# A change to a kernel

A Trainium2 kernel in raw Bass. Each change is traced through the code before it is run; then its result is given, and at the end why.

## The inputs

From the reference program:

~~~python
kernel_name = 'mk_seq_postln_d4_jaxref_r8_2ce64b'
~~~

The reference program's inputs, by name, type and shape:

~~~text
L0_attn_query: float32 [1, 2048, 128]
L0_attn_Wq: float32 [128, 128]
L0_attn_bq: float32 [128]
L0_attn_Wk: float32 [128, 128]
L0_attn_bk: float32 [128]
L0_attn_Wv: float32 [128, 128]
L0_attn_bv: float32 [128]
L0_attn_Wo: float32 [128, 128]
L0_attn_bo: float32 [128]
L0_ffn_router_w: float32 [8, 128]
L0_ffn_router_b: float32 [8]
L0_ffn_w1: float32 [8, 1024, 128]
L0_ffn_b1: float32 [8, 1024]
L0_ffn_w2: float32 [8, 128, 512]
L0_ffn_b2: float32 [8, 128]
L1_attn_Wq: float32 [128, 128]
L1_attn_bq: float32 [128]
L1_attn_Wk: float32 [128, 128]
L1_attn_bk: float32 [128]
L1_attn_Wv: float32 [128, 128]
L1_attn_bv: float32 [128]
L1_attn_Wo: float32 [128, 128]
L1_attn_bo: float32 [128]
L1_attn_decay_param: float32 []
L1_ffn_w1_w: float32 [512, 128]
L1_ffn_w1_s: float32 [512]
L1_ffn_w2_w: float32 [512, 128]
L1_ffn_w2_s: float32 [512]
L1_ffn_h1_w: float32 [512, 512]
L1_ffn_h1_s: float32 [512]
L1_ffn_h2_w: float32 [512, 512]
L1_ffn_h2_s: float32 [512]
L1_ffn_w3_w: float32 [128, 512]
L1_ffn_w3_s: float32 [128]
L2_attn_W_in: float32 [128, 256]
L2_attn_conv_x_w: float32 [4, 1, 128]
L2_attn_conv_x_b: float32 [128]
L2_attn_conv_z_w: float32 [4, 1, 128]
L2_attn_conv_z_b: float32 [128]
L2_attn_W_xdbl: float32 [128, 96]
L2_attn_W_dt: float32 [64, 128]
L2_attn_inv_dt: float32 [128]
L2_attn_D: float32 [128]
L2_attn_W_out: float32 [256, 128]
L2_attn_b_out: float32 [128]
L2_ffn_wqkv: float32 [2, 128, 1536]
L2_ffn_q_scale: float32 [2, 64]
L2_ffn_k_scale: float32 [2, 64]
L2_ffn_wo: float32 [2, 512, 128]
L2_ffn_ln_g: float32 [2, 128]
L2_ffn_ln_b: float32 [2, 128]
L2_ffn_w1: float32 [2, 128, 682]
L2_ffn_b1: float32 [2, 682]
L2_ffn_w2: float32 [2, 341, 128]
L2_ffn_b2: float32 [2, 128]
L3_attn_scaling: float32 [64]
L3_attn_qkv_w: float32 [1536, 128]
L3_attn_qkv_b: float32 [1536]
L3_attn_o_w: float32 [128, 1024]
L3_attn_o_b: float32 [128]
L3_ffn_w1_w: float32 [512, 128]
L3_ffn_w1_s: float32 [512]
L3_ffn_w2_w: float32 [512, 128]
L3_ffn_w2_s: float32 [512]
L3_ffn_h1_w: float32 [512, 512]
L3_ffn_h1_s: float32 [512]
L3_ffn_h2_w: float32 [512, 512]
L3_ffn_h2_s: float32 [512]
L3_ffn_w3_w: float32 [128, 512]
L3_ffn_w3_s: float32 [128]
~~~

## The kernel

This version passes the check below. Parts that the changes do not touch are left out, as marked.

~~~python
from contextlib import ExitStack
import numpy as np
import concourse.bass as bass
from concourse import mybir
F32 = mybir.dt.float32
BF16 = mybir.dt.bfloat16
F16 = mybir.dt.float16
I32 = mybir.dt.int32
U32 = mybir.dt.uint32
ALU = mybir.AluOpType
ACT = mybir.ActivationFunctionType
AX = mybir.AxisListType
T, P, NT, NB = 2048, 128, 16, 4
# ... lines 14 to 16 left out
SPEC = [
    ("ident", 128), ("bmask", 128), ("hmask", 16), ("sin", 16), ("cos", 16), ("ones", 128),
    ("b0", 384), ("bo0", 128), ("rb", 8), ("iota8", 8), ("mb1", 64), ("mb2", 8),
# ... lines 20 to 38 left out
        self.sem, self.base = sem, base
# ... lines 40 to 61 left out
        self.PS = ctx.enter_context(nc.psum_tensor("PS", [P, 8, 512], F32))
# ... lines 63 to 65 left out
    def counter(self, name, n):
        if name not in self.sems:
            if self.retired:
                self.sems[name], self.raised[name] = self.retired.pop()
            else:
                self.sems[name], self.raised[name] = self.ctx.enter_context(self.nc.semaphore("s_" + name)), 0
        base = self.raised[name]
        self.raised[name] = base + n
        return Signal(self.sems[name], base)
# ... lines 75 to 77 left out
    def c(self, name, a=0, b=None, p0=0, p1=P):
        o, w = OFF[name]
        return self.CB[p0:p1, o + a:o + (w if b is None else b)]
# ... lines 81 to 86 left out
    def bank(self, b, n=512, p0=0, p1=P):
# ... lines 88 to 96 left out
class Loads:
# ... lines 98 to 119 left out
    def sp_taps(self, e, after_l1):
        e.wait_ge(*after_l1.end(4))
        e.dma_start(self.k.W2[:, 0:1024], self.k.A["cw"].broadcast_to([P, 1024])).then_inc(self.cw.sem, 16)
# ... lines 123 to 138 left out
class Transpose:
# ... lines 140 to 159 left out
    def act(self, e):
        k = self.k
        for b in (1, 3):
            e.wait_ge(*self.done(b + 1))
            e.activation(k.XT[:, b * 512:(b + 1) * 512], k.bank(self.banks[1]), ACT.Copy).then_inc(self.odd.sem)
# ... lines 165 to 169 left out
class ShiftedTranspose:
# ... lines 171 to 178 left out
    def pe(self, e):
        k = self.k
        for b in range(NB):
            if self.rows:
                self.rows(e, b)
            if b >= 2:
                self.ready(e, b - 2)
            for j in range(4):
                i = e.transpose(k.PS[:, b % 2, j * 128:(j + 1) * 128], k.X[:, 4 * b + j, :], k.eye)
            i.then_inc(self.done.sem)
    def act(self, e):
        k = self.k
        for b in range(NB):
            e.wait_ge(*self.done(b + 1))
            e.activation(k.XT[64:128, b * 512 + 1:(b + 1) * 512 + 1], k.bank(b % 2, p0=64), ACT.Copy).then_inc(self.upper.sem)
    def dve(self, e):
        k = self.k
        for b in range(NB):
            e.wait_ge(*self.done(b + 1))
            e.tensor_copy(k.XT[0:64, b * 512:(b + 1) * 512], k.bank(b % 2, p1=64)).then_inc(self.lower.sem)
def rsqrt(k, e, o, v, n, slot, step, at):
    a, b = k.NR[:, 0, slot:slot + n], k.NR[:, 1, slot:slot + n]
    e.wait_ge(*step(at))
    e.tensor_single_scalar(a.bitcast(I32), v.bitcast(I32), 1, ALU.logical_shift_right).then_inc(step.sem)
    e.wait_ge(*step(at + 1))
    e.tensor_scalar(o.bitcast(I32), a.bitcast(I32), -1.0, 1597463007.0, ALU.mult, ALU.add).then_inc(step.sem)
    for r in range(3):
        e.wait_ge(*step(at + 2 + 3 * r))
        e.tensor_tensor(a, o, o, ALU.mult).then_inc(step.sem)
        e.wait_ge(*step(at + 3 + 3 * r))
        e.scalar_tensor_tensor(out=b, in0=a, scalar=-0.5, in1=v, op0=ALU.mult, op1=ALU.mult).then_inc(step.sem)
        e.wait_ge(*step(at + 4 + 3 * r))
        e.scalar_tensor_tensor(out=o, in0=b, scalar=1.5, in1=o, op0=ALU.add, op1=ALU.mult).then_inc(step.sem)
    return at + 11
class LayerNorm:
    STEPS = 13
    def __init__(self, k):
        self.k = k
        self.added = k.counter("ln_added", NB)
        self.stats = k.counter("ln_stats", 8 * NB)
        self.step = k.counter("ln_steps", self.STEPS)
        self.even = k.counter("x_even_rows", 8)
        self.odd = k.counter("x_odd_rows", 8)
    def rows(self, e, b):
        e.wait_ge(*self.even(2 * (b + 1)))
        e.wait_ge(*self.odd(2 * (b + 1)))
    def dve(self, e, b, src):
        self.dve_add(e, b, src)
        self.dve_stats(e, b)
    def dve_add(self, e, b, src):
        xs = self.k.X[:, 4 * b:4 * b + 4, :]
        e.tensor_tensor(xs, src, xs, ALU.add).then_inc(self.added.sem)
    def dve_stats(self, e, b, part=0, parts=1):
        k, n = self.k, 4 // parts
        xs = k.X[:, 4 * b:4 * b + 4, :]
        e.wait_ge(*self.added(b + 1))
        for j in range(n * part, n * part + n):
            e.bn_stats(k.ST[:, b, j, :], xs[:, j, :]).then_inc(self.stats.sem)
        e.wait_ge(*self.stats(8 * b + 2 * n * part + n))
        for j in range(n * part, n * part + n):
            e.bn_aggr(k.MV[:, b, j, :], k.ST[:, b, j, :]).then_inc(self.stats.sem)
    def dve_scale(self, e):
        k = self.k
        var, rs, off = self.scales()
        e.wait_ge(*self.stats(8 * NB))
        e.tensor_scalar(four4(var), k.MV[:, :, :, 1], 1e-5, None, ALU.add).then_inc(self.step.sem)
        at = rsqrt(k, e, rs, var, 16, 0, self.step, 1)
        e.wait_ge(*self.step(at))
        e.scalar_tensor_tensor(out=four4(off), in0=k.MV[:, :, :, 0], scalar=-1.0, in1=four4(rs), op0=ALU.mult, op1=ALU.mult).then_inc(self.step.sem)
        for t in range(0, NT, 2):
            e.tensor_scalar(k.X[:, t, :], k.X[:, t, :], k.MV[:, t // 4, t % 4, 0:1], rs[:, t:t + 1], ALU.subtract, ALU.mult).then_inc(self.even.sem)
    def act_scale(self, e):
        k = self.k
        var, rs, off = self.scales()
        e.wait_ge(*self.step(self.STEPS))
        for t in range(1, NT, 2):
            e.activation(k.X[:, t, :], k.X[:, t, :], ACT.Identity, scale=rs[:, t:t + 1], bias=off[:, t:t + 1]).then_inc(self.odd.sem)
    def scales(self):
        nr = self.k.NR
        return nr[:, 2, 0:16], nr[:, 2, 16:32], nr[:, 2, 32:48]
# ... lines 259 to 265 stand in the diff
        wk = k.wk
        self.wqkv, self.wo = k.W2[:, 0:384], k.W2[:, 384:512]
        tiles = lambda ap: ap.rearrange("p (t f) -> p t f", t=NT)
        self.Q, self.K, self.V = tiles(wk(0, 2048)), tiles(wk(2048, 2048)), tiles(wk(4096, NT * 129))
        o = 4096 + NT * 129
        self.TMP = [wk(o + i * 512, 512) for i in range(2)]
        o += 1024
        self.K4 = [four(wk(o + i * 512, 512)) for i in range(2)]
        o += 1024
        self.R = four(wk(o, 576))
        o += 576
        self.QT, self.CQT = wk(o, 2048), wk(o + 2048, 2048)
        o += 4096
        self.NUM = [wk(o + i * 288, 288) for i in range(3)]
        o += 864
        self.AO = tiles(wk(o, 2048))
        o += 2048
        self.SM = [wk(o + i * 64, 64) for i in range(2)]
        self.AT = self.QT
        self.xt = Transpose(k, self.x_loaded)
# ... lines 286 to 305 stand in the diff
        self.out = k.counter("l0_out", 4)
        self.ln = LayerNorm(k)
    def x_loaded(self, e, b):
        if not b:
            e.wait_ge(*self.ld.cb(16))
            e.wait_ge(*self.ld.x(16))
    def pe(self, e):
        k, PS = self.k, self.k.PS
        self.xt.pe(e)
        e.wait_ge(*self.ld.w2(16))
        def project(t):
            if t % 4 == 0:
                self.xt.ready(e, t // 4)
# ... lines 319 to 325 stand in the diff
        e.wait_ge(*self.ones(1))
        for t in range(NT + 1):
            if t + 3 < NT:
                project(t + 3)
# ... lines 330 to 336 stand in the diff
        for b in range(NB):
            if b >= 2:
                e.wait_ge(*self.qt(b - 1))
            else:
                e.wait_ge(*self.norm(64))
# ... lines 342 to 348 stand in the diff
                e.wait_ge(*self.cqt(t // 4 + 1))
            for br, src in enumerate((self.QT, self.CQT)):
                n = 2 * t + br
                if n >= 4:
                    e.wait_ge(*self.cosine(n - 3))
                e.matmul(k.bank(2 + n % 4, 288), src[:, t * 128:(t + 1) * 128], self.R[:, 2 * br:2 * br + 2, :], start=True, stop=True).then_inc(self.num.sem)
        for b in range(NB):
            if b >= 2:
                e.wait_ge(*self.at(b - 1))
            for j in range(4):
                e.wait_ge(*self.ao(4 * b + j + 1))
                i = e.transpose(PS[:, b % 2, j * 128:(j + 1) * 128], self.AO[:, 4 * b + j, :], k.eye)
            i.then_inc(self.aotr.sem)
        for b in range(NB):
            e.wait_ge(*self.at(b + 1))
            if b >= 2:
                e.wait_ge(*self.ln.added(b - 1))
            for j in range(4):
                t = 4 * b + j
                i = e.matmul(PS[:, 6 + b % 2, j * 128:(j + 1) * 128], self.AT[:, t * 128:(t + 1) * 128], self.wo, start=True, stop=True)
            i.then_inc(self.out.sem)
    def act(self, e):
        k, PS, c = self.k, self.k.PS, self.k.c
        self.xt.act(e)
# ... lines 373 to 379 stand in the diff
                kb, sn, cs = self.K4[u % 2], c("sin", u, u + 1), c("cos", u, u + 1)
                if u >= 2:
                    e.wait_ge(*self.kv(u - 1))
                e.wait_ge(*self.norm(4 * u + self.KN))
                e.activation(kb[:, 0, :], self.K[:, u, :], ACT.Copy, scale=sn)
                e.activation(kb[:, 1, :], self.K[:, u, :], ACT.Copy, scale=cs)
                e.wait_ge(*self.comp(u + 1))
                e.activation(kb[:, 3, :], kb[:, 2, :], ACT.Copy, scale=cs)
                e.activation(kb[:, 2, :], kb[:, 2, :], ACT.Copy, scale=sn).then_inc(self.scaled.sem)
        for b in range(NB):
            e.wait_ge(*self.qtr(b + 1))
            e.activation(self.QT[:, b * 512:(b + 1) * 512], k.bank(b % 2), ACT.Copy).then_inc(self.qt.sem)
        for t in range(NT):
            nb = self.NUM[t % 3]
            if t >= 3:
                e.wait_ge(*self.ao(t - 2))
            for i in range(2):
                n = 2 * t + i
                e.wait_ge(*self.num(n + 1))
                e.activation(nb[:, 144 * i:144 * i + 144], PS[:, 2 + n % 4, 0:144], ACT.Copy, scale=c("sin", t, t + 1)).then_inc(self.sine.sem)
        for b in range(NB):
            e.wait_ge(*self.aotr(b + 1))
            e.activation(self.AT[:, b * 512:(b + 1) * 512], k.bank(b % 2), ACT.Copy).then_inc(self.at.sem)
    def dve(self, e):
        k, PS, c = self.k, self.k.PS, self.k.c
        self.xt.dve(e)
        for t in range(NT + 1):
            u = t - 1
            if t < NT:
                bk, sm = (2, 3, 0, 1)[t % 4], self.SM[t % 2]
                qk = self.TMP[t % 2][:, 0:256]
                g = qk.rearrange("p (g d) -> p g d", d=8)
                if t >= 2:
                    e.wait_ge(*self.norm(4 * (t - 2) + self.QN))
                e.wait_ge(*self.proj(t + 1))
                e.tensor_tensor(qk, PS[:, bk, 0:256], c("b0", 0, 256), ALU.add).then_inc(self.soft.sem)
            if t:
                sv, gv = self.SM[u % 2][:, 32:64], self.TMP[u % 2][:, 0:256].rearrange("p (g d) -> p g d", d=8)
# ... lines 418 to 442 stand in the diff
            e.tensor_scalar(self.CQT[:, s_], self.QT[:, s_], -1.0, 1.0, ALU.mult, ALU.add).then_inc(self.cqt.sem)
        for t in range(NT + 1):
            if t < NT:
                nb = self.NUM[t % 3]
                for i in range(2):
                    n, half = 2 * t + i, nb[:, 144 * i:144 * i + 144]
                    e.wait_ge(*self.sine(n + 1))
                    e.scalar_tensor_tensor(out=half, in0=PS[:, 2 + n % 4, 144:288], scalar=c("cos", t, t + 1), in1=half, op0=ALU.mult, op1=ALU.add).then_inc(self.cosine.sem)
# ... lines 451 to 463 stand in the diff
            e.wait_ge(*self.out(b + 1))
            self.ln.dve(e, b, four(PS[:, 6 + b % 2, :]))
    def pool(self, e):
        k, c = self.k, self.k.c
        e.memset(self.V[:, :, 128], 1.0).then_inc(self.ones.sem)
        self.xt.ready(e, 3)
        e.tensor_tensor(k.X[:, :, :], k.X[:, :, :], c("bo0").unsqueeze(1).broadcast_to([P, NT, P]), ALU.add).then_inc(self.biased.sem)
        for t in range(NT):
            if t >= 2:
                e.wait_ge(*self.kv(t - 1))
            e.wait_ge(*self.norm(4 * t + self.KN))
# ... lines 475 to 481 stand in the diff
        self.k, self.ld = k, ld
        wk = k.wk
        self.XH, self.XL = wk(0, 1024).bitcast(F16), wk(1024, 1024).bitcast(F16)
        self.WH = [wk(2048 + x * 1536, 768).bitcast(F16) for x in range(8)]
        self.WL = [wk(2816 + x * 1536, 768).bitcast(F16) for x in range(8)]
        self.G3 = wk(14336, 1024).bitcast(BF16)
        self.GS = [wk(15360 + i * 512, 512) for i in range(2)]
        self.S1 = [wk(16384 + i * 512, 512) for i in range(4)]
        self.HP = [wk(18432 + i * 512, 512).bitcast(F16).rearrange("p (s n) -> p s n", s=2) for i in range(4)]
        self.TM = wk(20480, 512)
        self.ACC = [k.XB[:, :, :].rearrange("p t f -> p (t f)"), wk(20992, 512)]
        self.MB1, self.MB2 = wk(21504, 64), wk(21568, 8)
        by = lambda ap, w=8: ap.rearrange("p (t e) -> p t e", e=w)
        self.GP = by(k.XT[:, 1024:1792], 48).bitcast(BF16)
        self.G, self.L = by(k.XT[:, 1792:1920]), by(k.XT[:, 1920:2048])
        self.M8, self.IX, self.IF, self.O1 = (by(k.W2[:, i * 128:(i + 1) * 128]) for i in range(4))
        self.RG, self.GW = by(self.ACC[0][:, 0:128]), by(self.ACC[0][:, 128:192], 16)
        self.router = k.W2[:, 512:520]
        self.before = before
        self.begin = Barrier(k)
        self.xtr = k.counter("moe_x_transposed", 4)
        self.xh = k.counter("moe_x_high", 4)
        self.xl = k.counter("moe_x_low", 4)
        self.wh = k.counter("moe_w_high", 64)
        self.wl = k.counter("moe_w_low", 64)
        self.bias = k.counter("moe_biases", 2)
        self.zero = k.counter("moe_gates_zero", 1)
        self.logit = k.counter("moe_logits", 1)
        self.top = k.counter("moe_top", 46)
        self.gexp = k.counter("moe_gate_exp", 1)
        self.gtr = k.counter("moe_gates_transposed", 4)
        self.gt = k.counter("moe_gt", 4)
        self.up = k.counter("moe_up", 256)
        self.gbc = k.counter("moe_gate_spread", 32)
        self.gs = k.counter("moe_gate_row", 32)
        self.silu = k.counter("moe_silu", 128)
        self.gated = k.counter("moe_gated", 32)
        self.hid = k.counter("moe_hidden", 128)
        self.hh = k.counter("moe_hidden_high", 128)
        self.hl = k.counter("moe_hidden_low", 128)
        self.down = k.counter("moe_down", 128)
        self.summed = k.counter("moe_summed", 28)
        self.otr = k.counter("moe_out_transposed", 4)
        self.ln = LayerNorm(k)
    AHEAD = 4
    @staticmethod
    def job(i):
        return i // 32, i // 4 % 8, i % 4
    def w_parts(self, x, part):
        W0 = self.k.W0
        for src, o, n in ((W0[:, x * 1024:(x + 1) * 1024], 0, 256), (W0[:, 8192 + x * 512:8192 + (x + 1) * 512], 1024, 128)):
            yield src[:, part * n:(part + 1) * n], slice(o + part * n, o + (part + 1) * n)
    def pe(self, e):
        k, PS = self.k, self.k.PS
        self.begin.meet(e)
        for b in range(NB):
            self.before.rows(e, b)
            if b >= 2:
                e.wait_ge(*self.xl(b - 1))
            for j in range(4):
                i = e.transpose(PS[:, b % 2, j * 128:(j + 1) * 128], k.X[:, 4 * b + j, :], k.eye)
            i.then_inc(self.xtr.sem)
        for t in range(NT):
            if t % 4 == 0:
                e.wait_ge(*self.xh(t // 4 + 1))
            i = e.matmul(PS[:, 7, t * 8:t * 8 + 8], k.XT[:, t * 128:(t + 1) * 128], self.router, start=True, stop=True)
        i.then_inc(self.logit.sem)
        def first(i):
            b, x, kb = self.job(i)
            s_ = slice(b * 512, (b + 1) * 512)
            if i < 32 and not kb:
                e.wait_ge(*self.wl(8 * x + 8))
            if not i:
                e.wait_ge(*self.xl(4))
            for half in range(2):
                bk, o = (i % 2, kb * 128) if not half else (2 + i % 3, 512 + kb * 128)
                if not half and i >= 2:
                    e.wait_ge(*self.silu(i - 1))
                if half and i >= 3:
                    e.wait_ge(*self.hid(i - 2))
                e.matmul(k.bank(bk), self.WH[x][:, o:o + 128], self.XH[:, s_], start=True, stop=False)
                e.matmul(k.bank(bk), self.WL[x][:, o:o + 128], self.XH[:, s_], start=False, stop=False)
                e.matmul(k.bank(bk), self.WH[x][:, o:o + 128], self.XL[:, s_], start=False, stop=True).then_inc(self.up.sem)
# ... lines 565 to 615 left out
        k, PS = self.k, self.k.PS
# ... lines 617 to 622 left out
    def act(self, e):
# ... lines 624 to 626 left out
        def w_high(x, part):
            if not part:
                e.wait_ge(*self.ld.moe[x](32))
            for src, q in self.w_parts(x, part):
                e.activation(self.WH[x][:, q], src, ACT.Copy, scale=64.0).then_inc(self.wh.sem)
# ... lines 632 to 634 left out
        for b in range(NB):
            s_ = slice(b * 512, (b + 1) * 512)
            e.wait_ge(*self.xtr(b + 1))
            e.activation(k.XT[:, s_], k.bank(b % 2), ACT.Copy)
            e.activation(self.XH[:, s_], k.bank(b % 2), ACT.Copy).then_inc(self.xh.sem)
# ... lines 640 to 643 left out
        for i in range(128 + 1):
# ... lines 645 to 658 left out
            if 1 <= i:
# ... lines 660 to 663 left out
                e.activation(self.HP[j % 4][:, 0, :], self.S1[j % 4], ACT.Copy, scale=0.125).then_inc(self.hh.sem)
# ... lines 665 to 667 left out
    def act_gates(self, e, b):
        e.wait_ge(*self.gtr(b + 1))
        e.activation(self.G3[0:96, b * 512:(b + 1) * 512], self.k.bank(5, p1=96), ACT.Copy).then_inc(self.gt.sem)
    def act_spread(self, e, n):
# ... lines 672 to 674 left out
        e.activation(self.GS[n % 2], self.k.bank(5), ACT.Copy, scale=1.0 / 64).then_inc(self.gs.sem)
    def dve(self, e):
        k, PS, c = self.k, self.k.PS, self.k.c
# ... lines 678 to 732 left out
    def gates(self, e):
        k, PS, c, top = self.k, self.k.PS, self.k.c, self.top
        tok = lambda ap, w=8: ap.unsqueeze(2).broadcast_to([P, NT, w])
        G, L, M8, IX, IF, O1, RG, GW, GP = self.G, self.L, self.M8, self.IX, self.IF, self.O1, self.RG, self.GW, self.GP
        e.wait_ge(*self.logit(1))
        e.tensor_tensor(L, PS[:, 7, 0:128].rearrange("p (t e) -> p t e", t=NT), c("rb").unsqueeze(1).broadcast_to([P, NT, 8]), ALU.add).then_inc(top.sem)
# ... lines 739 to 750 left out
        e.reciprocal(GW[:, 2, :], GW[:, 2, :]).then_inc(top.sem)
        e.wait_ge(*top(37))
        e.tensor_tensor(GW[:, 3, :], GW[:, 1, :], GW[:, 2, :], ALU.mult).then_inc(top.sem)
        iota = c("iota8").unsqueeze(1).broadcast_to([P, NT, 8])
        e.tensor_tensor(G, iota, IF[:, :, 0:1].broadcast_to([P, NT, 8]), ALU.is_equal)
        e.tensor_tensor(O1, iota, IF[:, :, 1:2].broadcast_to([P, NT, 8]), ALU.is_equal).then_inc(top.sem)
# ... lines 757 to 784 left out
class DecayAttention:
# ... lines 786 to 788 left out
    def __init__(self, k, ld, before):
# ... lines 790 to 794 left out
        self.K, self.V = tiles(wk(4096, 2048)), tiles(wk(6144, 2048))
# ... lines 796 to 801 left out
        self.before = before
# ... lines 803 to 807 left out
        self.proj = k.counter("l1_qk", 8)
# ... lines 809 to 822 left out
    def pe(self, e):
        k, PS, w = self.k, self.k.PS, self.w
        self.begin.meet(e)
        self.xt.pe(e)
        for b in range(NB):
            s_ = slice(b * 512, (b + 1) * 512)
            self.xt.ready(e, b)
            for h in range(2):
# ... lines 831 to 833 left out
                e.matmul(k.bank(2 + n % 4), w[:, h * 128:(h + 1) * 128], k.XT[:, s_], start=True, stop=True).then_inc(self.proj.sem)
        for p in range(9):
# ... lines 836 to 844 left out
            if p:
# ... lines 846 to 850 left out
                for j in range(2):
                    t = 2 * u + j
                    i = e.matmul(PS[:, u % 2, j * 128:(j + 1) * 128], self.K[:, t, :], self.V[:, t, :], start=True, stop=True)
                i.then_inc(self.prod.sem)
        for b in range(NB + 1):
# ... lines 856 to 864 left out
            if b:
# ... lines 866 to 868 left out
                for j in range(4):
# ... lines 870 to 873 left out
                    i = e.matmul(o_, self.V[:, t, :], self.PT[u % 2][:, j * 128:(j + 1) * 128], start=t == 0, stop=True)
# ... lines 875 to 885 left out
    def act(self, e):
# ... lines 887 to 909 left out
        for b in range(NB):
            e.wait_ge(*self.outs(b + 1))
            e.activation(self.OT[:, b * 512:(b + 1) * 512], k.bank(2 + b), ACT.Copy).then_inc(self.ot.sem)
    def dve(self, e):
        k, PS, c, SC = self.k, self.k.PS, self.k.c, self.SC
# ... lines 915 to 929 left out
        for b in range(NB):
            s_, tb, at = slice(b * 512, (b + 1) * 512), self.TM[b], 5 * b
            e.wait_ge(*self.proj(2 * b + 1))
# ... lines 933 to 936 left out
            e.tensor_tensor(self.QDT[:, s_].rearrange("p (c n) -> p c n", n=128), self.QT[:, s_].rearrange("p (c n) -> p c n", n=128),
                            self.DROW.unsqueeze(1).broadcast_to([P, 4, 128]), ALU.mult).then_inc(self.qk.sem)
            e.wait_ge(*self.proj(2 * b + 2))
# ... lines 940 to 946 left out
        for p in range(10):
            if p < 8:
# ... lines 949 to 955 left out
                e.tensor_tensor(two(tb[:, 0:256]), p4[:, :, 0, :], bias[:, 0:1, :].broadcast_to([P, 2, 128]), ALU.add).then_inc(self.kvs.sem)
                e.tensor_tensor(self.V[:, 2 * p:2 * p + 2, :], p4[:, :, 1, :], bias[:, 1:2, :].broadcast_to([P, 2, 128]), ALU.add).then_inc(self.kvs.sem)
# ... lines 958 to 981 left out
        for b in range(NB):
# ... lines 983 to 985 left out
            e.tensor_tensor(four(self.PT[b % 2]), four(k.bank(6 + b % 2)), self.DT.unsqueeze(1).broadcast_to([P, 4, 128]), ALU.mult).then_inc(self.prob.sem)
# ... lines 987 to 990 left out
    def pool(self, e):
# ... lines 992 to 994 left out
        e.tensor_tensor(k.X[:, :, :], k.X[:, :, :], k.c("l1bo").unsqueeze(1).broadcast_to([P, NT, P]), ALU.add).then_inc(self.biased.sem)
class Ternary:
    BY = [2.0 ** -7, 2.0 ** -14]
    def __init__(self, k, W, aux, loaded, f, before, banks=(0, 1)):
# ... lines 999 to 1013 left out
        self.before, self.xbanks = before, banks
# ... lines 1015 to 1038 left out
        k, PS = self.k, self.k.PS
# ... lines 1040 to 1086 left out
    def act(self, e):
# ... lines 1088 to 1090 left out
        for i in range(4):
            q = slice(i * 256, (i + 1) * 256)
            e.activation(self.WP[0][:, q], self.W[:, q], ACT.Copy).then_inc(self.wh.sem)
        self.before.act_scale(e)
        for b in range(NB):
            s_ = slice(b * 512, (b + 1) * 512)
            e.wait_ge(*self.xtr(b + 1))
            e.activation(self.XP[0][:, s_], k.bank(self.xbanks[b % 2]), ACT.Copy).then_inc(self.xh.sem)
        for n in range(17):
# ... lines 1100 to 1105 left out
            if n:
                m = n - 1
                e.wait_ge(*self.gated(m + 1))
                e.activation(self.HA[0][:, m % 4, m // 4 * 512:(m // 4 + 1) * 512], self.GT[m % 3], ACT.Copy).then_inc(self.high0.sem)
        for i in range(4):
            e.activation(self.HP[1][0][:, i, :], self.h[1][:, i, :], ACT.Copy).then_inc(self.hh1.sem)
        e.wait_ge(*self.scales(3))
        for n in range(33):
# ... lines 1114 to 1121 left out
            if 1 <= n <= 16:
                m = n - 1
                e.wait_ge(*self.gelu(n))
                e.activation(self.HB[0][:, m % 4, m // 4 * 512:(m // 4 + 1) * 512], self.S1[m % 3], ACT.Copy, scale=self.BY[1]).then_inc(self.high1.sem)
    def dve(self, e):
        k, PS, c, f = self.k, self.k.PS, self.k.c, self.f
# ... lines 1128 to 1156 left out
        for b in range(NB):
# ... lines 1158 to 1160 left out
            e.tensor_tensor(k.XB[:, :, :], four(PS[:, 2 + (b + 4) % 6, :]), c(f + "s3").unsqueeze(1).broadcast_to([P, 4, P]), ALU.mult).then_inc(self.scaled.sem)
# ... lines 1162 to 1178 left out
class Mamba:
    UNITS = 32
    def __init__(self, k, ld, before, tables):
# ... lines 1182 to 1196 left out
        self.before = before
# ... lines 1198 to 1204 left out
        self.proj = k.counter("mb_proj", 4)
# ... lines 1206 to 1232 left out
    XBANK, LBANK, TBANK = (0, 1, 6, 7), (2, 3, 7, 7), (4, 5, 7, 7)
# ... lines 1234 to 1241 left out
        k, PS = self.k, self.k.PS
# ... lines 1243 to 1289 left out
    def pe_low(self, e, b):
# ... lines 1291 to 1296 left out
        e.matmul(self.k.PS[0:96, self.LBANK[b], :], self.w_x, self.U[:, b * 512:(b + 1) * 512], start=True, stop=True).then_inc(self.proj.sem)
# ... lines 1298 to 1341 left out
        PS = self.k.PS
# ... lines 1343 to 1403 left out
    def act_low(self, e, b):
        s_, bk = slice(b * 512, (b + 1) * 512), self.LBANK[b]
        e.wait_ge(*self.proj(b + 1))
        e.activation(self.LOW[0:64, s_], self.k.bank(bk, p1=64), ACT.Copy).then_inc(self.low.sem)
        e.activation(self.SPL[64:96, s_], self.k.bank(bk, p0=64, p1=96), ACT.Copy).then_inc(self.high.sem)
    def act_mid(self, e, b):
        s_ = slice(b * 512, (b + 1) * 512)
        e.wait_ge(*self.rem(b + 1))
        e.activation(self.SPL[32:64, s_], self.REM[b][32:64, :], ACT.Copy).then_inc(self.mid.sem)
# ... lines 1413 to 1436 left out
    def copy_c(self, e, u, b):
# ... lines 1438 to 1441 left out
        e.activation(self.CS[i % 4], self.k.bank(6), ACT.Copy).then_inc(self.cs.sem)
    def act_gate(self, e, b):
        e.wait_ge(*self.zconv(b + 1))
        e.activation(self.ZS[:, b * 512:(b + 1) * 512], self.k.bank(7), ACT.Copy).then_inc(self.zraw.sem)
    def dve(self, e):
        k, c, PS = self.k, self.k.c, self.k.PS
# ... lines 1448 to 1532 left out
    def pool(self, e):
        k = self.k
        e.wait_ge(*self.ld.cw(16))
        for i in range(2):
            w = self.w_in[:, i * 128:(i + 1) * 128].unsqueeze(1).broadcast_to([P, 4, 128])
# ... lines 1538 to 1540 left out
        e.tensor_tensor(k.X[:, :, :], k.X[:, :, :], k.c("bout").unsqueeze(1).broadcast_to([P, NT, P]), ALU.add).then_inc(self.biased.sem)
# ... lines 1542 to 1566 left out
class LocalTables:
# ... lines 1568 to 1571 left out
        self.both = k.W0[:, 7252:11348]
# ... lines 1573 to 1589 left out
    def pool(self, e, l, n):
# ... lines 1591 to 1593 left out
        scale = k.c("qks", a, a + 32).unsqueeze(1).broadcast_to([P, 8, 32])
# ... lines 1595 to 1603 left out
class LocalAttention:
    STEPS = 13
    def __init__(self, k, ld, l, tables, before=None):
        self.k, self.ld, self.l, self.begin, self.before = k, ld, l, Barrier(k), before
# ... lines 1608 to 1632 left out
        self.proj = k.counter("la_qk_proj", 16)
# ... lines 1634 to 1689 left out
    def pe_project(self, e, t):
# ... lines 1691 to 1699 left out
        e.matmul(k.bank(1), k.XT[:, s_], self.wqkv[:, 512:1024], start=True, stop=True).then_inc(self.proj.sem)
# ... lines 1701 to 1719 left out
    def pe_scores(self, e, t, hg):
        k, PS = self.k, self.k.PS
        q, at = self.QT[t % 2], t % 4 * 128
        lo, bk = 0 if t else 64, 2 * hg
# ... lines 1724 to 1734 left out
        mask = k.cb("maskS", lo, 192).unsqueeze(1).broadcast_to([P, 2, 192 - lo])
        for half in range(2):
            e.matmul(PS[:, bk + half, 0:384].rearrange("p (h n) -> p h n", h=2)[:, :, lo:192], k.cb("identb"), mask, start=True, stop=False)
        for j in range(2):
            for half in range(2):
                own = slice(64 * half, 64 * half + 64)
                m = e.matmul(PS[:, bk + half, j * 192 + lo:j * 192 + 192], q[own, 2 * hg + j, :], self.KT[own, 2 * hg + j, at + lo:at + 192], start=False, stop=j == 1)
        m.then_inc(self.sim.sem)
    def pe_turn_probs(self, e, t, hg):
        k, PS = self.k, self.k.PS
        px, bk = self.PX[t % 2], 2 + 2 * hg
# ... lines 1746 to 1754 left out
        for i in range(4):
            m = e.transpose(PS[:, bk, i * 128:(i + 1) * 128], px[:, hg * 4 + i, 64:192], k.eye)
        m.then_inc(self.ptr.sem)
        if t:
            for i in range(4):
                m = e.matmul(PS[64:128, bk + 1, i * 64:(i + 1) * 64], px[:, hg * 4 + i, 0:64], k.eye[:, 0:64], start=True, stop=True)
            m.then_inc(self.ptr2.sem)
    def pe_weigh(self, e, i):
        k, PS, t = self.k, self.k.PS, i - 4
        bk, v, before = 6 + i % 2, self.VV[t % 6], self.VV[(t - 1) % 6]
# ... lines 1765 to 1768 left out
        for j in range(4):
            if j % 2 == 0:
                e.wait_ge(*self.pt(self.turned(t, j // 2)))
            for q in range(2):
                h = 2 * j + q
                m = e.matmul(PS[64 * q:64 * q + 64, bk, j * 128:(j + 1) * 128], v[:, h, :], self.PT[:, h, 0:128], start=True, stop=True)
            if t:
                for q in range(2):
                    h = 2 * j + q
                    m = e.matmul(PS[64 * q:64 * q + 64, bk, j * 128:j * 128 + 64], before[:, h, :], self.PT[:, h, 128:192], start=False, stop=True, skip_group_check=True)
# ... lines 1779 to 1804 left out
    def act_project(self, e, t):
# ... lines 1806 to 1808 left out
        e.wait_ge(*self.proj(t + 1))
        e.activation(self.QK[t % 2].rearrange("p (b n) -> p b n", b=2), self.k.PS[:, 0:2, :], ACT.Copy).then_inc(self.qk.sem)
    def act_values(self, e, t):
# ... lines 1812 to 1814 left out
        e.activation(self.VV[t % 6], self.k.PS[:, 6 + (t + 1) % 2, :].rearrange("p (h d) -> p h d", h=8), ACT.Copy).then_inc(self.v.sem)
# ... lines 1816 to 1820 left out
    def act_turn_heads(self, e, t):
# ... lines 1822 to 1825 left out
        e.activation(self.QT[t % 2], k.PS[:, 4, :].rearrange("p (h n) -> p h n", h=4), ACT.Copy).then_inc(self.heads.sem)
        kt = k.PS[:, 5, :].rearrange("p (h n) -> p h n", h=4)
        e.activation(self.KT[:, :, 64 + t % 4 * 128:192 + t % 4 * 128], kt, ACT.Copy).then_inc(self.heads.sem)
        if t % 4 == 3 and t + 1 < NT:
            e.activation(self.KT[:, :, 0:64], kt[:, :, 64:128], ACT.Copy).then_inc(self.wrapped.sem)
    def act_exp(self, e, t, hg):
        nm, px, den, lo = self.NM[t % 2], self.PX[t % 2], self.DEN[t % 2], 0 if t else 64
# ... lines 1833 to 1837 left out
        for i in range(4):
            h, c0 = hg * 4 + i, (i // 2) * 192
            m = e.activation(px[:, h, lo:192], self.k.PS[:, 2 * hg + i % 2, c0 + lo:c0 + 192], ACT.Exp, bias=nm[:, h:h + 1], scale=1.0, accum_out=den[:, 0, h:h + 1])
        m.then_inc(self.exp.sem)
    def act_turn_probs(self, e, t, hg):
        k, hs, bk = self.k, slice(hg * 4, hg * 4 + 4), 2 + 2 * hg
# ... lines 1844 to 1846 left out
        e.activation(self.PT[:, hs, 0:128], k.bank(bk).rearrange("p (h n) -> p h n", h=4), ACT.Copy).then_inc(self.pt.sem)
        if t:
            e.wait_ge(*self.ptr2(2 * (t - 1) + hg + 1))
            e.activation(self.PT[64:128, hs, 128:192], k.PS[64:128, bk + 1, 0:256].rearrange("p (h n) -> p h n", h=4), ACT.Copy).then_inc(self.pt.sem)
    def act_weigh(self, e, i):
# ... lines 1852 to 1855 left out
        e.activation(self.OTT, self.k.bank(6 + i % 2), ACT.Copy).then_inc(self.ott.sem)
    def dve(self, e):
# ... lines 1858 to 1867 left out
        for i in range(NT + 5):
# ... lines 1869 to 1875 left out
            if 3 <= i < NT + 3:
                den = self.DEN[(i - 3) % 2]
                e.wait_ge(*self.exp(2 * (i - 3) + 2))
                e.reciprocal(den[:, 1, :], den[:, 0, :]).then_inc(self.rden.sem)
# ... lines 1880 to 1888 left out
            if 1 <= i <= NT:
# ... lines 1890 to 1892 left out
                e.tensor_tensor(r4, r4, self.RS.unsqueeze(2).broadcast_to([P, 16, 64]), ALU.mult).then_inc(self.rot.sem)
            if 2 <= i < NT + 2:
                self.dve_top(e, i - 2, 1)
    def dve_cosines(self, e, t):
# ... lines 1897 to 1900 left out
        e.tensor_tensor(four_(self.RO[t % 2]), four_(self.QK[t % 2]), self.CT[:, t, :, :].unsqueeze(2).broadcast_to([P, 2, 8, 64]), ALU.mult).then_inc(self.cos.sem)
# ... lines 1902 to 1920 left out
    def pool(self, e):
# ... lines 1922 to 1924 left out
        for i in range(1, NT + 3):
            if i <= NT:
# ... lines 1927 to 1932 left out
                for hf in range(2):
                    e.tensor_tensor(p5[:, :, :, hf, :], q5[:, :, :, 1 - hf, :],
                                    self.SN[:, t, :, hf * 32:hf * 32 + 32].unsqueeze(2).broadcast_to([P, 2, 8, 32]), ALU.mult).then_inc(self.sin.sem)
            if 3 <= i:
                t = i - 3
                px, den, lo = self.PX[t % 2], self.DEN[t % 2], 0 if t else 64
                e.wait_ge(*self.rden(t + 1))
                for hg in range(2):
                    hs = slice(hg * 4, hg * 4 + 4)
                    e.tensor_tensor(px[:, hs, lo:192], px[:, hs, lo:192], den[:, 1, hs].unsqueeze(2).broadcast_to([P, 4, 192 - lo]), ALU.mult).then_inc(self.prob.sem)
class LocalFeedForward:
# ... lines 1944 to 1975 left out
        k, PS = self.k, self.k.PS
# ... lines 1977 to 2035 left out
        k, c, l, nr, PS = self.k, self.k.c, self.l, self.k.NR, self.k.PS
# ... lines 2037 to 2078 left out
    def pool(self, e):
# ... lines 2080 to 2090 left out
        e.tensor_tensor(k.X[:, :, :], k.X[:, :, :], row.unsqueeze(1).broadcast_to([P, NT, P]), ALU.add).then_inc(self.biased.sem)
class LastConstants:
# ... lines 2093 to 2103 left out
    def pe(self, e):
        k = self.k
        e.wait_ge(*self.ld.l3w(16))
        for p in range(8):
            i = e.matmul(k.bank(7, 128), k.c("vbc", p // 2, p // 2 + 1).broadcast_to([P, P]), self.ow[:, p, :], start=p == 0, stop=p == 7)
# ... lines 2109 to 2123 left out
    def pool(self, e):
# ... lines 2125 to 2127 left out
        e.tensor_copy(self.WK2.rearrange("p (h a d) -> p h a d", a=2, d=64), heads(self.wkv[:, 0:256]).unsqueeze(2).broadcast_to([P, 4, 2, 64])).then_inc(done.sem)
# ... lines 2129 to 2140 left out
class Attention:
# ... lines 2142 to 2147 left out
    def __init__(self, k, ld, const, before):
# ... lines 2149 to 2169 left out
        self.V = k.W0[:, 0:4096].rearrange("p (t g d) -> p t g d", t=NT, g=4)
# ... lines 2171 to 2173 left out
        self.before = before
# ... lines 2175 to 2202 left out
        self.den = k.counter("l3_denominators", 32)
# ... lines 2204 to 2294 left out
    def pe_max(self, e, ji, u):
# ... lines 2296 to 2304 left out
        bk = self.max_bank(n_)
# ... lines 2306 to 2309 left out
        e.matmul(k.bank(bk), q[0:64, ts_], self.KH[0:64, g, ks], start=True, stop=True)
        e.matmul(k.bank(bk + 1), q[64:128, ts_], self.KH[64:128, g, ks], start=True, stop=True).then_inc(self.maxs.sem)
    def pe_row(self, e, ji):
        k, PS = self.k, self.k.PS
# ... lines 2314 to 2318 left out
        for t in range(4):
            for i in range(2):
                m = e.matmul(PS[64 * i:64 * i + 64, 5, t * 128:(t + 1) * 128], self.NM[ji % 2][:, t, i:i + 1].broadcast_to([P, 64]), k.cb("identb"), start=True, stop=True)
# ... lines 2322 to 2337 left out
    def pe_weigh(self, e, ji, kt):
# ... lines 2339 to 2342 left out
        for i in range(2):
            m = e.matmul(k.PS[64 * i:64 * i + 64, 4, :], self.V[:, kt, g, :], self.PTB[kt // 2 % 2][:, kt % 2, i, :], start=kt == 0, stop=kt == NT - 1)
        m.then_inc(self.pv.sem)
    def pe_sum(self, e, ji):
# ... lines 2347 to 2357 left out
        m.then_inc(self.den.sem)
    def pe_products(self, e, b):
        PS = self.k.PS
# ... lines 2361 to 2367 left out
        PS = self.k.PS
# ... lines 2369 to 2401 left out
    def act_keys(self, e, n):
        k, c, g, b, bk = self.k, self.k.c, n // 4, n % 4, n % 3
        s_, bias = slice(b * 512, (b + 1) * 512), c("kb", g, g + 1)
        e.wait_ge(*self.kproj(n + 1))
        e.activation(self.KH[:, g, s_], k.bank(bk), ACT.Identity, bias=bias).then_inc(self.khigh.sem)
        if g:
            e.activation(self.KF[n - 4], k.bank(bk), ACT.Identity, bias=bias).then_inc(self.kfull.sem)
    def act_values(self, e, t):
        k, n = self.k, 16 + t
        e.wait_ge(*self.vproj(t + 1))
        e.activation(self.V[:, t, :, :], k.bank(n % 3, 256).rearrange("p (g d) -> p g d", g=4), ACT.Copy).then_inc(self.v.sem)
# ... lines 2413 to 2421 left out
    def act_row(self, e, ji):
# ... lines 2423 to 2425 left out
        e.activation(self.MX[ji % 2], self.k.bank(5), ACT.Copy).then_inc(self.rows.sem)
# ... lines 2427 to 2434 left out
    def act_output(self, e, ji):
# ... lines 2436 to 2438 left out
        e.activation(self.OU, self.k.bank(4), ACT.Copy).then_inc(self.ou.sem)
    def act_denominators(self, e, ji):
        e.wait_ge(*self.den(ji + 1))
        if ji:
            e.wait_ge(*self.dstored(16 * ji))
        e.activation(self.DN, self.k.bank(5), ACT.Copy).then_inc(self.dcopy.sem)
    def sp(self, e):
        for ji in range(31):
# ... lines 2447 to 2457 left out
            for i in range(2):
                e.dma_start(self.RC[64 * i:64 * i + 64, :], self.rdens[i:i + 1, :].broadcast_to([64, 512])).then_inc(self.rwide.sem, 16)
# ... lines 2460 to 2501 left out
    def dve_keys(self, e, n):
        k, g, b, bk = self.k, n // 4, n % 4, n % 3
        e.wait_ge(*self.khigh(n + 1))
        s_ = slice(b * 512, (b + 1) * 512)
        e.scalar_tensor_tensor(out=self.KL[:, g, s_], in0=k.bank(bk), scalar=k.c("kb", g, g + 1), in1=self.KH[:, g, s_], op0=ALU.add, op1=ALU.subtract).then_inc(self.klow0.sem)
# ... lines 2507 to 2511 left out
    def dve_max(self, e, ji, u):
# ... lines 2513 to 2517 left out
        bk = self.max_bank(16 * ji + u)
        e.tensor_reduce(self.PM[ji % 2][:, u // 4, :, u % 4], self.k.PS[:, bk:bk + 2, :], AX.X, ALU.max).then_inc(self.maxes.sem)
# ... lines 2520 to 2524 left out
    def dve_sum(self, e, ji, kt):
# ... lines 2526 to 2528 left out
        if not kt and ji >= 2:
            e.wait_ge(*self.den(ji - 1))
# ... lines 2531 to 2540 left out
    def dve_invert(self, e, ji):
# ... lines 2542 to 2544 left out
        e.reciprocal(self.R8, self.D8).then_inc(self.rden.sem)
    def dve_last_invert(self, e):
        e.wait_ge(*self.den(32))
        e.wait_ge(*self.ot(31))
        for j in range(4):
            s_ = slice(j * 128, (j + 1) * 128)
            e.reciprocal(self.RC[:, s_], self.k.PS[:, 5, s_]).then_inc(self.rden.sem)
    def pool(self, e):
# ... lines 2553 to 2560 left out
        e.tensor_tensor(k.X[:, :, :], k.X[:, :, :], self.const.OB.unsqueeze(1).broadcast_to([P, NT, P]), ALU.add).then_inc(self.biased.sem)
# ... lines 2562 to 2573 left out
    def pool_sum(self, e, ji, kt):
# ... lines 2575 to 2577 left out
        if not kt and ji >= 2:
            e.wait_ge(*self.den(ji - 1))
# ... lines 2580 to 2659 left out
def rows(v):
    return np.broadcast_to(v.reshape(1, -1), (P, v.size))
# ... lines 2662 to 2670 left out
def lay_out(i):
# ... lines 2672 to 2676 left out
    s["bmask"] = (ar[:, None] // 8 == ar[None] // 8).astype(f)
# ... lines 2678 to 2681 left out
    s["b0"] = rows(np.concatenate([i["L0_attn_bq"], i["L0_attn_bk"], i["L0_attn_bv"]]))
# ... lines 2683 to 2690 left out
    s["decay"] = np.broadcast_to(np.asarray(i["L1_attn_decay_param"]).reshape(1, 1), (P, 1))
# ... lines 2692 to 2753 left out
    inv = (f(1.0) / f(10000.0) ** (half / f(64))).astype(f)
    fr = t.astype(f)[:, None] * inv[None]
# ... lines 2756 to 2773 left out
~~~

## The check

Each version is built for the chip and then run in the instruction-level simulator with its race detector on. The run must end, and the outputs must be finite and agree with the reference within bounds. A version can fail by a data race, a semaphore race, a deadlock, NaN or inf, wrong values, a read of memory that it has not written, or a refusal by the build. The simulator fills memory that was never written with NaN and refuses most reads of bytes that still belong to an earlier tile.

## Change 1, to the kernel above

~~~diff
--- before.py
+++ after.py
@@ -259,7 +259,7 @@
 def four4(ap):
     return ap.rearrange("p (s j) -> p s j", j=4)
 class L0Attention:
-    BIAS, MAX, SHIFT, VBIAS = range(1, 5)
+    BIAS, MAX, SHIFT = range(1, 4)
     SUM, INV, KN, QN = range(1, 5)
     def __init__(self, k, ld):
         self.k, self.ld = k, ld
@@ -286,20 +286,22 @@
         self.ones = k.counter("v_ones", 1)
         self.biased = k.counter("x_biased", 1)
         self.proj = k.counter("l0_qkv", 16)
-        self.soft = k.counter("l0_shifted", 64)
+        self.soft = k.counter("l0_shifted", 48)
+        self.v = k.counter("l0_v", 16)
         self.exps = k.counter("l0_exp", 16)
         self.norm = k.counter("l0_normed", 64)
         self.comp = k.counter("l0_complement", 16)
         self.scaled = k.counter("l0_k_scaled", 16)
         self.kv = k.counter("l0_kv", 16)
-        self.r = k.counter("l0_r", 8)
+        self.r = k.counter("l0_r", 12)
         self.qtr = k.counter("l0_q_transposed", 4)
         self.qt = k.counter("l0_qt", 4)
         self.cqt = k.counter("l0_cqt", 4)
         self.num = k.counter("l0_numerators", 32)
         self.sine = k.counter("l0_sine_part", 32)
         self.cosine = k.counter("l0_cosine_part", 32)
-        self.quot = k.counter("l0_quotient", 48)
+        self.inv = k.counter("l0_inverse", 32)
+        self.quot = k.counter("l0_quotient", 16)
         self.ao = k.counter("l0_ao", 16)
         self.aotr = k.counter("l0_ao_transposed", 4)
         self.at = k.counter("l0_at", 4)
@@ -319,7 +321,8 @@
             if t == 2:
                 self.xt.ready(e, 3)
             if t >= 4:
-                e.wait_ge(*self.soft(4 * (t - 4) + self.VBIAS))
+                e.wait_ge(*self.soft(3 * (t - 4) + self.BIAS))
+                e.wait_ge(*self.v(t - 3))
             e.matmul(k.bank((2, 3, 0, 1)[t % 4], 384), k.XT[:, t * 128:(t + 1) * 128], self.wqkv, start=True, stop=True).then_inc(self.proj.sem)
         for t in range(3):
             project(t)
@@ -330,7 +333,7 @@
             if t:
                 u = t - 1
                 e.wait_ge(*self.scaled(u + 1))
-                e.wait_ge(*self.soft(4 * u + self.VBIAS))
+                e.wait_ge(*self.v(u + 1))
                 for s in range(4):
                     i = e.matmul(k.bank(4 + s, 129), self.K4[u % 2][:, s, :], self.V[:, u, 0:129], start=u == 0, stop=u == NT - 1)
                 i.then_inc(self.kv.sem)
@@ -342,7 +345,7 @@
             for j in range(4):
                 i = e.transpose(PS[:, b % 2, j * 128:(j + 1) * 128], self.Q[:, 4 * b + j, :], k.eye)
             i.then_inc(self.qtr.sem)
-        e.wait_ge(*self.r(8))
+        e.wait_ge(*self.r(12))
         for t in range(NT):
             if t % 4 == 0:
                 e.wait_ge(*self.qt(t // 4 + 1))
@@ -373,7 +376,9 @@
         for t in range(NT + 1):
             if t < NT:
                 qk = self.TMP[t % 2][:, 0:256]
-                e.wait_ge(*self.soft(4 * t + self.SHIFT))
+                e.wait_ge(*self.proj(t + 1))
+                e.activation(self.V[:, t, 0:128], PS[:, (2, 3, 0, 1)[t % 4], 256:384], ACT.Copy).then_inc(self.v.sem)
+                e.wait_ge(*self.soft(3 * t + self.SHIFT))
                 e.activation(qk, qk, ACT.Exp).then_inc(self.exps.sem)
             if t:
                 u = t - 1
@@ -418,25 +423,26 @@
                 e.wait_ge(*self.exps(u + 1))
                 e.tensor_reduce(sv, gv, AX.X, ALU.add).then_inc(self.norm.sem)
             if t < NT:
-                e.wait_ge(*self.soft(4 * t + self.BIAS))
+                e.wait_ge(*self.soft(3 * t + self.BIAS))
                 e.tensor_reduce(sm[:, 0:32], g, AX.X, ALU.max).then_inc(self.soft.sem)
             if t:
                 e.wait_ge(*self.norm(4 * u + self.SUM))
                 e.reciprocal(sv, sv).then_inc(self.norm.sem)
             if t < NT:
-                e.wait_ge(*self.soft(4 * t + self.MAX))
+                e.wait_ge(*self.soft(3 * t + self.MAX))
                 e.tensor_tensor(g, g, sm[:, 0:32].unsqueeze(2).broadcast_to([P, 32, 8]), ALU.subtract).then_inc(self.soft.sem)
             if t:
                 r = sv.unsqueeze(2).broadcast_to([P, 32, 8])
                 e.wait_ge(*self.norm(4 * u + self.INV))
                 e.tensor_tensor(self.K[:, u, :].rearrange("p (g d) -> p g d", d=8), gv[:, 16:32, :], r[:, 16:32, :], ALU.mult).then_inc(self.norm.sem)
                 e.tensor_tensor(self.Q[:, u, :].rearrange("p (g d) -> p g d", d=8), gv[:, 0:16, :], r[:, 0:16, :], ALU.mult).then_inc(self.norm.sem)
-            if t < NT:
-                e.tensor_tensor(self.V[:, t, 0:128], PS[:, bk, 256:384], c("b0", 256, 384), ALU.add).then_inc(self.soft.sem)
         e.wait_ge(*self.kv(16))
         for s in range(4):
-            e.tensor_tensor(self.R[:, s, 0:128], PS[:, 4 + s, 0:128], c("bmask"), ALU.mult).then_inc(self.r.sem)
+            e.scalar_tensor_tensor(out=self.R[:, s, 0:128], in0=c("b0", 256, 384), scalar=PS[:, 4 + s, 128:129], in1=PS[:, 4 + s, 0:128], op0=ALU.mult, op1=ALU.add).then_inc(self.r.sem)
             e.tensor_scalar(self.R[:, s, 128:144], c("hmask"), PS[:, 4 + s, 128:129], None, ALU.mult).then_inc(self.r.sem)
+        for s in range(4):
+            e.wait_ge(*self.r(2 * s + 1))
+            e.tensor_tensor(self.R[:, s, 0:128], self.R[:, s, 0:128], c("bmask"), ALU.mult).then_inc(self.r.sem)
         for b in range(NB):
             s_ = slice(b * 512, (b + 1) * 512)
             e.wait_ge(*self.qt(b + 1))
@@ -451,13 +457,11 @@
             if t:
                 u = t - 1
                 n2 = self.NUM[u % 3].rearrange("p (b f) -> p b f", b=2)
-                den, nv = n2[:, :, 128:144], n2[:, :, 0:128].rearrange("p b (h d) -> p b h d", d=8)
+                den = n2[:, :, 128:144]
                 e.wait_ge(*self.cosine(2 * u + 2))
-                e.tensor_scalar(den, den, 1e-6, None, ALU.max).then_inc(self.quot.sem)
-                e.wait_ge(*self.quot(3 * u + 1))
-                e.reciprocal(den, den).then_inc(self.quot.sem)
-                e.wait_ge(*self.quot(3 * u + 2))
-                e.tensor_tensor(nv, nv, den.unsqueeze(3).broadcast_to([P, 2, 16, 8]), ALU.mult).then_inc(self.quot.sem)
+                e.tensor_scalar(den, den, 1e-6, None, ALU.max).then_inc(self.inv.sem)
+                e.wait_ge(*self.inv(2 * u + 1))
+                e.reciprocal(den, den).then_inc(self.inv.sem)
         for b in range(NB):
             if not b:
                 e.wait_ge(*self.biased(1))
@@ -475,7 +479,11 @@
             e.tensor_scalar(self.K4[t % 2][:, 2, :], self.K[:, t, :], -1.0, 1.0, ALU.mult, ALU.add).then_inc(self.comp.sem)
         for t in range(NT):
             nb = self.NUM[t % 3]
-            e.wait_ge(*self.quot(3 * t + 3))
+            n2 = nb.rearrange("p (b f) -> p b f", b=2)
+            den, nv = n2[:, :, 128:144], n2[:, :, 0:128].rearrange("p b (h d) -> p b h d", d=8)
+            e.wait_ge(*self.inv(2 * t + 2))
+            e.tensor_tensor(nv, nv, den.unsqueeze(3).broadcast_to([P, 2, 16, 8]), ALU.mult).then_inc(self.quot.sem)
+            e.wait_ge(*self.quot(t + 1))
             e.tensor_tensor(self.AO[:, t, :], nb[:, 0:128], nb[:, 144:272], ALU.add).then_inc(self.ao.sem)
 class Experts:
     def __init__(self, k, ld, before):
~~~

### Trace

1. The hunks in order.
- Constants: `VBIAS` goes, leaving `BIAS, MAX, SHIFT` = 1, 2, 3.
- Counters: `soft` 64→48, new `v` 16, `r` 8→12, new `inv` 32, `quot` 48→16.
- PE `project`: waits on `soft(3*(t-4)+1)` and `v(t-3)` before rewriting banks 2,3,0,1.
- PE kv matmuls: wait on `v(u+1)`.
- PE numerators: `r(12)`.
- ACT: copies PSUM columns 256:384 to `V[:, t, 0:128]`.
- DVE: `soft` indices become 3 per tile; the V add is removed; R is built by `scalar_tensor_tensor`, then masked in place.
- DVE quotient: only clamp and reciprocal, counted by `inv`.
- Pool: multiplies by the reciprocal, then adds the two halves into `AO`.

2. Do the `soft` numbers fit? Per tile, DVE raises it after the bias add, the max reduction and the subtraction: 3t+1, 3t+2, 3t+3. The max waits for 3t+1, the subtraction for 3t+2, and the ACT exp for 3t+3. For t=0 these are 1, 2, 3; for t=7 they are 22, 23, 24; for t=15 they are 46, 47, 48, equal to the reserved 48. Every printed L0 use has been converted, and no `VBIAS` use remains there.

3. Can PE overwrite a projection bank before both readers finish? Tile 4 reuses bank 2 of tile 0. It waits for `soft(1)`, the DVE read of columns 0:256, and `v(1)`, the ACT read of 256:384. Tile 15 waits for `soft(34)` and `v(12)`, both belonging to tile 11. Both readers are covered.

4. After the last projection, banks 0 and 1 receive the Q transposes behind only `norm(64)` for b=0,1. That used to cover the V read because it was on DVE; the read is now on ACT. The PE trip t=16 executes `e.wait_ge(*self.v(u + 1))` with u=15, hence `v(16)`, before the transposes. Banks 0 and 1 were last read for tiles 14 and 15, so that wait covers them. Numerators in banks 2 and 3 come later still.

5. Does kv read complete V? ACT writes columns 0:128 and raises `v` on that same activation. Pool fills column 128, and PE holds `ones(1)`. The two writes are disjoint in bytes. At u=0 `v(1)` suffices, at u=15 `v(16)`. No other new writer touches V.

6. Can the new ACT wait close a cycle? ACT trip t wants `proj(t+1)`, which PE issues in trip t-3. PE trip 1 issues project(4) after `v(1)`, from ACT trip 0, and `soft(1)`, from DVE trip 0. ACT trip 4 needs project(4); before it PE needs nothing beyond trip 0's work. PE trip 12 issues project(15), needing `v(12)` from ACT trip 11 and `soft(34)` from DVE trip 11. PE's earlier `scaled(11)` comes from ACT trip 11, which needs `comp(11)`, `kv(9)` and DVE's K for tile 10. DVE trip 11 gives that after `exps(11)`, from ACT trip 10. No arrow goes forward in trip number, and DVE's waits on ACT and PE, like ACT's waits on PE, go backward. The drain at t=16 has no ACT V copy.

7. Both DVE and ACT wait for `proj(t+1)` and then read the same bank over all partitions: DVE `PS[:, bk, 0:256]`, ACT `256:384`. Is this a bank conflict? The Trainium skill's PSUM page says that reads by two engines of one bank and quadrant at the same time collide on silicon, and nothing here orders the pair. Whether the simulated check reports it is another matter. In `act_keys`, ACT raises `khigh` and for g>0 reads `k.bank(bk)` again into `KF`; `dve_keys` waits only for `khigh(n+1)` and reads the same whole bank. No printed line orders those two reads, and that version passes. As data, two reads do not race. The suspicion stays as a residual risk, with evidence that the checker does not flag it.

8. Is dropping the V bias made good? The kv product is the sum over tokens of K4·V, and column 128 holds the sum of K4, since V's last column is 1. With the bias, each entry would gain bias[d]·ksum[p]. The new line computes `c("b0", 256, 384)` times `PS[:, 4+s, 128:129]` plus `PS[:, 4+s, 0:128]`, exactly that. `b0` is broadcast by `rows` over all partitions. The block mask follows, as before. Denominator columns 128:144 still use ksum alone. Only rounding changes.

9. Operand legality of that line: in0 in SBUF, in1 in PSUM, pointer scalar in PSUM. The PSUM page permits one PSUM tensor input and does not count pointer scalars. The output is fp32 in SBUF. The shapes are [128,128], [128,1], [128,128].

10. `r` order: the first loop yields, for s=0, 1 and 2, up to 8 for s=3. The mask for s waits for `r(2*s+1)`: 1, 3, 5, 7, which are the matching product writes. ScalarE, VectorE and GpSimdE queues are strict FIFO, and the waits name completed increments. Masks raise 9..12; PE waits for 12, so R is complete, and the reads of banks 4 and 5 are finished before the numerators write banks 2..5.

11. Quotient, DVE: after `cosine(2u+2)`, the clamp raises 2u+1, and the reciprocal waits for it and raises 2u+2. For u=0 that is 1, 2; for u=7, 15, 16; for u=15, 31, 32. Pool waits for `inv(2t+2)`. Are both NUM halves visible to Pool too? DVE waited for the two cosine writes before the clamp, so `inv` carries them.

12. Pool then multiplies `nv` in place, raises `quot` to t+1, waits for it, and adds halves 0:128 and 144:272. All operands are SBUF, and each partition stays with its own core. With 16 trips `quot` ends at 16. Its shape [P,2,16,8] is the one DVE used.

13. Reuse of NUM: for t=3 ACT waits for `ao(1)`, which Pool raises after its multiply and add on slot 0; DVE's cosine write follows `sine`. At t=15 it is `ao(13)`, tile 12, same slot. Pool reads `den` only before `ao`. Slots are safe, and DVE never waits for Pool ahead of giving `inv`, so nothing circles: ACT t needs Pool t-3, which needs DVE's inverse in trip t-2, behind only `sine` up to tile t-2. For t=3 that DVE trip 1 needs `sine(4)`, from ACT tile 1, already done.

14. Two more counters are live. The names `l0_v` and `l0_inverse` meet no printed clash. The retirement code is partly left out, so the semaphore total cannot be formed.

15. Weighing: sums, waits, slots and arithmetic all close. The riskiest new access is ACT's read of `PS[..., 256:384]` and its V write. Bank reuse is closed by `v(t-3)` and `v(u+1)`; the only loose end is the simultaneous read with DVE, which could be reported as a bank conflict, though the `KF` read in the passing code speaks against that. The forecast is a pass.

Verdict before the run: it passes the check (chance of passing: 87 in 100).

### Result

The version failed with a data race.

~~~text
PsumBankConflict: PSUM bank conflict (core 0): Activation READ(PS) and the earlier DVE READ(PS) both use PSUM bank 2, partitions 0-31, and nothing orders them: the earlier instruction is DVE instruction #3 and engine Activation is only synchronized with DVE instructions through #1.
Prior Instruction I-22393 : DVE TensorTensor wait:S[s_l0_qkv]>=1 out=[dt.float32@WK_set+6160:[[21700, 128], [1, 256]]] in=[dt.float32@PS_set+1024:[[4096, 128], [1, 256]], dt.float32@CB_set+432:[[2921, 128], [1, 256]]] op=AluOpType.add  update:S[s_l0_shifted]++1
Current Instruction I-15912 : ACT Activation wait:S[s_l0_qkv]>=1 out=[dt.float32@WK_set+4096:[[21700, 128], [1, 128]]] in=[dt.float32@PS_set+1280:[[4096, 128], [1, 128]], 0, 1, 0] func=ActivationFunctionType.Copy  update:S[s_l0_v]++1
~~~

## Trying a fix

Step 7 names this pair: DVE's `c("b0", 0, 256)` add and ACT's new V copy, `s_l0_qkv`>=1, bank 2, tile 0. ACT knows DVE only through #1, not #3. ACT must wait for `soft(3 * t + self.BIAS)` before copying, on every tile.

~~~diff
--- before.py
+++ after.py
@@ -378,4 +378,5 @@
                 qk = self.TMP[t % 2][:, 0:256]
                 e.wait_ge(*self.proj(t + 1))
+                e.wait_ge(*self.soft(3 * t + self.BIAS))
                 e.activation(self.V[:, t, 0:128], PS[:, (2, 3, 0, 1)[t % 4], 256:384], ACT.Copy).then_inc(self.v.sem)
                 e.wait_ge(*self.soft(3 * t + self.SHIFT))
~~~

DVE's bias add completes before ACT reads the same bank, and DVE returns to that bank only after `proj(t+5)`, which PE issues behind `v(t+1)`. The add in trip t needs no ACT work of trip t, so no cycle forms; no count changes. The remaining risk is a fault further on that the first hid, in the R product, the Pool quotient or the semaphore total. Chance of passing: 88 in 100.

The patched version passed the check.

The run confirms that one ACT wait on `soft(3 * t + self.BIAS)` clears the check; it was not run on a chip. It cures the fault, giving up the overlap of the two bank reads. Placing the copy after the `SHIFT` wait would also order them. The forecast's "only after `proj(t+5)`" fits tiles 0 to 11; banks of tiles 12 to 15 are next written behind `v(16)`.

## Why change 1 failed

The deciding rule is stated by the Trainium skill's PSUM page: two engines may not access one bank and quadrant at once, two reads and disjoint columns included. Before the change the V add followed the bias add in DVE's queue, and ACT touched only SBUF there. By that page a chip raises `PSUM_COLLISION` where the reads overlap, and readers mostly get wrong data.

The trace in hindsight. Step 7 found the pair and cited the right rule, then dismissed it: "The suspicion stays as a residual risk, with evidence that the checker does not flag it." The evidence was the `KF` read in `act_keys` beside `dve_keys`. That analogy was never closed: the place where `dve_keys` is called, and with it any earlier wait, is not printed. A passing kernel whose ordering is partly unseen does not show that the checker ignores read-read conflicts.

The remark "As data, two reads do not race" was true but beside the point, since the result counts the bank conflict as a data race. Step 15 repeated the dismissal with "the `KF` read in the passing code speaks against that". The recounts in steps 2 to 6 and 10 to 13 hold, and the patched version leaves those counts as they were.

To carry over. When a PSUM read moves to another engine, list every access, read or write, that another engine makes to that bank in the same 32-partition quadrants, and require that waits order each pair that could otherwise overlap in time, even two reads of disjoint columns; a shared wait on the producer gives no such order.
